# A change to a kernel

A Trainium2 kernel in raw Bass. Each change is traced through the code before it is run; then its result is given, and at the end why.

## The inputs

From the reference program:

~~~python
kernel_name = 'mk_sandwich_d1_jaxref_r2_9a5a61'
~~~

The reference program's inputs, by name, type and shape:

~~~text
L0_attn_x: float32 [2, 4096, 512]
L0_attn_w_qkv: float32 [1536, 512]
L0_attn_w_proj: float32 [512, 512]
L0_attn_b_proj: float32 [512]
L0_ffn_Wq: float32 [512, 512]
L0_ffn_Wk: float32 [512, 512]
L0_ffn_Wv: float32 [512, 512]
L0_ffn_Wqa: float32 [512, 64]
L0_ffn_Wqb: float32 [64, 512]
L0_ffn_Wka: float32 [512, 64]
L0_ffn_Wkb: float32 [64, 512]
L0_ffn_Wg1a: float32 [512, 16]
L0_ffn_Wg1b: float32 [16, 512]
L0_ffn_bg1: float32 [512]
L0_ffn_Wg2a: float32 [512, 16]
L0_ffn_Wg2b: float32 [16, 512]
L0_ffn_bg2: float32 [512]
L0_ffn_We: float32 [512, 4]
L0_ffn_Wga: float32 [512, 64]
L0_ffn_Wgb: float32 [64, 512]
L0_ffn_norm_w: float32 [64]
L0_ffn_Wo: float32 [512, 512]
~~~

## The kernel

This version passes the check below. Parts that the changes do not touch are left out, as marked.

~~~python
import concourse.bass as bass
from concourse import mybir
from contextlib import ExitStack
BATCH, SEQ, C = 2, 4096, 512
P = 128
KT = C // P
TILES = SEQ // P
GT = 4
GROUPS = TILES // GT
H1, D1 = 16, 32
H2, D2 = 8, 64
PAIRS = H2 // 2
NEXP = 4
REGION = 13316
PATHS = 1 + NEXP
LORA, GLR = 64, 16
ROW_G, ROW_ONE = LORA, LORA + 2 * GLR
HALF = P // 2
NORMALIZER = 16.0
EPS = 1e-5
EPS_Z = 1.1920928955078125e-07
W_SCALE = 64.0
QZ_SCALE = 64.0
TINY = 1e-30
LS_SCALE = 16.0
S_SCALE = 8.0
REGION2 = 13056
ACT_SET_LN_EXP = 6
CONSTS = {}
_at = 0
for _name, _n in (("ident", P), ("causal", P), ("centred", P), ("halves", 2), ("blocks", P),
                  ("score", NEXP), ("one_rows", 1),
                  ("take_low", 1), ("take_high", 1)):
    CONSTS[_name] = (_at, _at + _n)
    _at += _n
N_CONSTS = _at
L_COLS = 2 * P + NEXP
def sandwich_kernel(nc, x_d, wqkv_d, wproj_d, bproj_d, wb_d, wl_d, ws_d, wo_d, nw_d, consts_d, out_d):
    f32, f16 = mybir.dt.float32, mybir.dt.float16
    ALU = mybir.AluOpType
    ACT = mybir.ActivationFunctionType
    X = mybir.AxisListType.X
    q_d = nc.dram_tensor("q_cols", [BATCH * TILES, P, KT * P], f32, kind="Internal").ap()
# ... lines 44 to 48 left out
    with ExitStack() as ctx:
        def sb(name, *shape, dt=f32):
            return ctx.enter_context(nc.sbuf_tensor(name, [P, *shape], dt))
# ... lines 52 to 62 left out
        def const(name):
            a, b = CONSTS[name]
            return cst[:, a:b]
        ident, causal, centred, halves = const("ident"), const("causal"), const("centred"), const("halves")
        blocks, score, one_rows = const("blocks"), const("score"), const("one_rows")
# ... lines 68 to 73 left out
        cursor = [0, 0]
        def cut(*shape, own=0, dt=f32):
            n = 1
            for k in shape:
                n *= k
            words = n // 2 if dt == f16 else n
            a = (region, region2)[own][:, cursor[own]:cursor[own] + words]
            cursor[own] += words
            if dt == f16:
                a = a.bitcast(f16)
            if len(shape) == 1:
                return a
            names = "abcd"[:len(shape)]
            return a.rearrange(f"p ({' '.join(names)}) -> p {' '.join(names)}", **dict(zip(names, shape)))
# ... lines 88 to 91 left out
        k16 = cut(2, C, dt=f16)
        assert cursor[0] <= REGION, cursor
        cursor[0] = 0
        moment = cut(KT, C)
        ctxT = cut(KT, P)
        cursor[0] = 2 * GT * C
        w_in = cut(KT, 2 * C)
        cursor[0] = 2 * GT * C
        mix_f = cut(KT, C)
        cursor[0] = 0
        qz, xn = cut(C), cut(2, C, dt=f16)
        xnT, qz16 = cut(2, KT, P, dt=f16), cut(2, KT, P, dt=f16)
        logit_s, lowf = cut(4), cut(2, P)
        low = cut(4, P, dt=f16)
        gch = cut(3 * C)
        logsig = cut(3, C)
        ls16 = gch[:, 0:2 * C].bitcast(f16).rearrange("p (x a b) -> p x a b", x=2, a=2)
        v, vm = cut(2, C), cut(NEXP, C)
        ep1, em1, ep2, em2 = cut(C), cut(C), cut(C), cut(C)
        q1g, k1g, q2g, k2g = ep1, em1, ep2, em2
        kd = cut(C)
        q1T, k1T, q2T, k2T = cut(PAIRS, P), cut(PAIRS, P), cut(PAIRS, P), cut(PAIRS, P)
        assert cursor[0] <= REGION, cursor
        qm = cut(NEXP, PAIRS, P, own=1)
        am1, am2 = cut(2, PAIRS, P, own=1), cut(2, PAIRS, P, own=1)
        state = cut(PAIRS, PATHS, P, own=1)
        carry = cut(PAIRS, PATHS, D2, own=1)
# ... lines 119 to 155 left out
        psum = ctx.enter_context(nc.psum_tensor("psum", [P, 8, 512], f32))
        bank = [psum[:, i, :] for i in range(8)]
        bank16 = [x.bitcast(f16) for x in bank]
        sems = {}
        def S(name):
            if name not in sems:
                sems[name] = ctx.enter_context(nc.semaphore(name))
            return sems[name]
        CREDITS = {
# ... lines 165 to 179 left out
        def cur(n):
            return n + 2
        def prev(n):
            return n + 1
        def loads(n, p):
            return (n - p) * 8 + 16
        def wait_alone(eng, sem, value):
            eng.wait_ge(sem, value)
            eng.nop(nofuse=True)
        def whole(ap):
            return ap.rearrange("p a b -> p (a b)")
        def batches(eng):
            return eng.Fori(0, BATCH)
# ... lines 193 to 195 left out
            def load_tile(u, slot):
                sp.dma_start(x4[:, slot, :], x_t[bass.ds(u, 1), :, :].rearrange("a p c -> (a p) c")).then_inc(S(f"x4{slot}_in"), 16)
            def load(j, p):
                sp.dma_start(xb[:, p, :], x_p[bass.ds(j, 1), p, :, :].rearrange("a p c -> (a p) c")).then_inc(S(f"xb{p}_in"), 16)
                sp.dma_start(qb[:, p, :, :].rearrange("p a b -> p (a b)"),
                             q_p[bass.ds(j, 1), p, :, :].rearrange("a p c -> (a p) c")).then_inc(S(f"qb{p}_in"), 16)
            def store(j, p):
                wait_alone(sp, S("out_ok"), cur(j * 2 + p))
                sp.dma_start(out_p[bass.ds(j, 1), p, :, :].rearrange("a p c -> (a p) c"), ob[:, p, :]).then_inc(S(f"out{p}"), 16)
# ... lines 205 to 237 left out
        def _(pe):
# ... lines 239 to 242 left out
            def mm3(out, lhs, rhs, start, stop):
                mm(out, lhs(0), rhs(0), start=start, stop=False)
                mm(out, lhs(0), rhs(1), start=False, stop=False)
                return mm(out, lhs(1), rhs(0), start=False, stop=stop)
            def den(n, p, ahead=True):
                pe.wait_ge(S(f"qb{p}_in"), loads(n, p))
                if ahead:
                    pe.wait_ge(S("carry_ok"), n)
                for g in range(KT):
                    last = mm(bank[3][:, g * P:(g + 1) * P], kden[:, g, :], qb[:, p, g, :], start=True, stop=True)
                last.then_inc(S("den_pe"), 1)
            def y_mm(n):
                pe.wait_ge(S("qz_ok"), cur(n))
                mm(bank[3], ones16[0:HALF, :], bias16[0:HALF, :], start=True, stop=False)
                for g in range(KT):
                    last = mm3(bank[3], lambda x: qz16[:, x, g, :], lambda x: mix[:, x, g, :], False, g == KT - 1)
                last.then_inc(S("y_pe"), 1)
# ... lines 260 to 278 left out
            def label_bc(n):
                pe.wait_ge(S("labi_ok"), cur(n))
                pe.wait_ge(S("am1_ok"), prev(n))
                mm(bank[0][:, 0:P], ones16[:, :], lab_i[:, :], start=True, stop=True).then_inc(S("rx_pe"), 1)
            def second(out, which, k):
                if which == 1:
                    return mm(out, low[:, 1, :], ws[:, 0, k, :], start=True, stop=True)
                h = slice(0, LORA) if which < 3 else slice(LORA, P)
                mm(out, low[:, which, :], ws[:, 0, k, :], start=True, stop=False)
                return mm(out, low[h, which, :], ws[h, 1, k, :], start=False, stop=True)
            def gates(n):
                pe.wait_ge(S("low_ok"), cur(n))
                pe.wait_ge(S("low0_ok"), cur(n))
                pe.wait_ge(S("am1_ok"), prev(n))
                pe.wait_ge(S("am2_ok"), prev(n))
                for k, which in ((0, 1), (1, 1), (2, 0)):
                    last = second(bank[4 + k], which, k)
                last.then_inc(S("g_pe"), 1)
            def wide(n, where, w0, done):
                for g in range(KT):
                    last = mm3(bank[where], lambda x: xnT[:, x, g, :], lambda x: wb[:, x, g, w0:w0 + C], g == 0, g == KT - 1)
                last.then_inc(S(done), 1)
            def project_v(n):
                pe.wait_ge(S("carry1_ok"), prev(n))
                wide(n, 1, 2 * C, "v_pe")
            def project_k2(n):
                pe.wait_ge(S("v_ok"), cur(n))
                second(bank[1], 3, 4).then_inc(S("k2_pe"), 1)
            def project_k(n):
                pe.wait_ge(S("mb_ok"), cur(n))
                for g in range(KT):
                    mm3(bank[0], lambda x: xnT[:, x, g, :], lambda x: wb[:, x, g, C:2 * C], g == 0, g == KT - 1)
            def project_q(n):
                pe.wait_ge(S("ls_ok"), cur(n))
                second(bank[4], 2, 3)
                wide(n, 5, 0, "q1_pe")
            def cumulate(n):
                pe.wait_ge(S("lsl_ok"), cur(n))
                pe.wait_ge(S("same_ok"), cur(n))
                pe.wait_ge(S("hm_ok"), cur(n))
                pe.wait_ge(S("kd_ok"), cur(n))
                pe.wait_ge(S("carry_ok"), prev(n))
                for gate, weights, done in ((0, centred16[:, :], "cum1_pe"), (1, same_d[:, :], "cum_pe")):
                    mm(bank[1 + gate], weights, ls16[:, 0, gate, :], start=True, stop=False)
                    mm(bank[1 + gate], weights, ls16[:, 1, gate, :], start=False, stop=True).then_inc(S(done), 1)
            def half_sums(n):
                pe.wait_ge(S("e1_ok"), cur(n))
                for pr in range(PAIRS):
# ... lines 327 to 333 left out
            def transposes(n):
                pe.wait_ge(S("sil_ok"), cur(n))
                for src, where, ready in ((q1g, 5, "q1g_ok"), (k1g, 0, "k1g_ok"), (q2g, 4, "q2g_ok"), (k2g, 6, "k2g_ok")):
                    pe.wait_ge(S(ready), cur(n))
                    for g in range(PAIRS):
                        last = nc.tensor.transpose(bank[where][:, g * P:(g + 1) * P], src[:, g * P:(g + 1) * P], ident)
                    last.then_inc(S("tr_pe"), 1)
            def scores(n, path):
                kT, qT, where, k_ready, q_ready = ((k1T, q1T, (0, 5), "k1T_ok", "q1T_ok"), (k2T, q2T, (4, 6), "k2T_ok", "q2T_ok"))[path]
                pe.wait_ge(S(q_ready), cur(n))
                pe.wait_ge(S(k_ready), cur(n))
                for pr in range(PAIRS):
                    for odd in range(2):
                        h = slice(odd * D2, odd * D2 + D2)
                        last = mm(bank[where[odd]][:, pr * P:(pr + 1) * P], kT[h, pr, :], qT[h, pr, :], start=True, stop=True)
                last.then_inc(S("a_pe"), 1)
            def state_products(n, p, ahead):
                pe.wait_ge(S("vm_ok"), cur(n))
                pe.wait_ge(S("exs_ok"), cur(n))
                for pr in range(PAIRS):
                    mm(bank[1][:, pr * P:(pr + 1) * P], k1g[:, pr * P:(pr + 1) * P], v[:, p, pr * P:(pr + 1) * P], start=True, stop=True)
                pe.wait_ge(S("e2_ok"), cur(n))
                if ahead:
                    pe.wait_ge(S("x1_ok"), cur(n + 1))
                for pr in range(PAIRS):
                    for odd in range(2):
                        h = 2 * pr + odd
                        last = mm(psum[odd * D2:odd * D2 + D2, 2 + pr // 2, (pr % 2) * 256:(pr % 2) * 256 + 256],
                                  k2g[:, h * D2:(h + 1) * D2], vm[:, :, h * D2:(h + 1) * D2], start=True, stop=True)
                last.then_inc(S("u_pe"), 1)
            def inter(n):
                pe.wait_ge(S("out_ok"), prev(n))
                pe.wait_ge(S("state_ok"), cur(n))
                pe.wait_ge(S("qm_ok"), cur(n))
                for pr in range(PAIRS):
                    for path in range(PATHS):
                        q = q1T[:, pr, :] if path == 0 else qm[:, path - 1, pr, :]
                        last = mm(bank[7][:, pr * P:(pr + 1) * P], q, state[:, pr, path, :],
                                  start=(pr == 0 and path == 0), stop=False, skip_group_check=True)
                last.then_inc(S("inter_pe"), 1)
            def intra(n, p):
                pe.wait_ge(S("am_ok"), cur(n))
                for pr in range(PAIRS):
                    for odd in range(2):
                        h = 2 * pr + odd
                        last = mm(bank[7][:, h * D2:(h + 1) * D2], am1[:, odd, pr, :], v[:, p, h * D2:(h + 1) * D2],
                                  start=False, stop=True, skip_group_check=True)
                last.then_inc(S("o_pe"), 1)
            def og_transpose(n):
                pe.wait_ge(S("og_ok"), cur(n))
                for g in range(KT):
                    for part in range(2):
                        at = (part * KT + g) * P
                        last = nc.tensor.transpose(bank16[7][:, at:at + P], og16[:, part, g * P:(g + 1) * P], ident16[:, :])
                last.then_inc(S("og_pe"), 1)
            def out_mm(n):
                pe.wait_ge(S("ogT_ok"), cur(n))
                for g in range(KT):
                    last = mm3(bank[7], lambda x: ogT[:, x, g, :], lambda x: wo[:, x, g, :], g == 0, g == KT - 1)
                last.then_inc(S("wo_pe"), 1)
            def step(n, p, front=True, back=True, ahead=True):
                m, mp = n - 1, 1 - p
                if front:
                    low_rank(n)
                    project_v(n)
                    gates(n)
                    project_k2(n)
                    label_bc(n)
                if back:
                    inter(m)
                    intra(m, mp)
                if ahead:
                    den(n + 1, mp)
                if front:
                    project_k(n)
                    project_q(n)
                if back:
                    og_transpose(m)
                if front:
                    cumulate(n)
                if back:
                    out_mm(m)
                if front:
                    half_sums(n)
                if ahead:
                    y_mm(n + 1)
                if front:
                    transposes(n)
# ... lines 422 to 438 left out
                def keys(g, p, t):
                    u = g * GT + t
                    pe.wait_ge(S("xT4_full"), cur(u))
                    pe.wait_ge(S("kl_ok"), prev(u))
                    for k in range(KT):
                        last = mm3(bank[2], lambda x: xT4[:, p, x, k, t * P:(t + 1) * P], lambda x: wqk[:, x, k, C:2 * C],
                                   k == 0, k == KT - 1)
                    last.then_inc(S("k_pe"), 1)
                def queries(g, p, m):
                    if m == 0:
                        pe.wait_ge(S("xT4_full"), g * GT + GT + 1)
                    pe.wait_ge(S("q_read"), g * KT + m + 1)
                    for k in range(KT):
                        last = mm3(bank[3], lambda x: wqk[:, x, k, m * P:(m + 1) * P], lambda x: xT4[:, p, x, k, :],
                                   k == 0, k == KT - 1)
                    last.then_inc(S("q_pe"), 1)
                def moments(g, p, t, first, final):
                    pe.wait_ge(S("kl_ok"), cur(g * GT + t))
                    for j in range(KT):
                        for x, y_, begins, ends in ((0, 0, True, False), (0, 1, False, False), (1, 0, False, True)):
                            last = mm(bank[4 + j], xn8[:, p * GT + t, x * C + j * P:x * C + (j + 1) * P], k16[:, y_, :],
                                      start=first and begins, stop=final and ends, skip_group_check=True)
                    last.then_inc(S("moment_pe"), 1)
                def group(g, p, first=False, ahead=True):
                    for t in range(GT):
                        keys(g, p, t)
                        if ahead:
                            transpose4(g + 1, 1 - p, t)
                        queries(g, p, t)
                        moments(g, p, t, first and t == 0, not ahead and t == GT - 1)
# ... lines 469 to 505 left out
        def _(act):
# ... lines 507 to 511 left out
            for k in range(KT):
                act.wait_ge(S(f"wqk{k}_in"), 16)
                ac(wqk[:, 0, k, :], w_in[:, k, :], ACT.Copy, scale=W_SCALE).then_inc(S("wqk_high"), 1)
            act.wait_ge(S("setup"), 1)
            def rstd_of(n, k, src, eps):
                ac(junk[:, :], src, ACT.Square, accum_out=ss[:, k, :]).then_inc(S(f"ss{k}_ok"), 1)
                act.wait_ge(S(f"ss{k}_ok"), n + 1)
                ac(lnv[:, k, :], ss[:, k, :], ACT.Ln, bias=eps[:, :], scale=1.0 / C).then_inc(S(f"lnv{k}_ok"), 1)
                act.wait_ge(S(f"lnv{k}_ok"), n + 1)
                ac(rstd[:, k, :], lnv[:, k, :], ACT.Exp, scale=-0.5).then_inc(S(f"rstd{k}"), 1)
            def to_cols(n, dst, where, k, done):
                act.wait_ge(S("tr_pe"), n * 4 + 2 + k)
                ac(dst.rearrange("p a b -> p (a b)"), bank[where], ACT.Copy).then_inc(S(done), 1)
            def ahead_centre(n, p):
                act.wait_ge(S(f"xb{p}_in"), loads(n, p))
                ac(junk[:, :], xb[:, p, :], ACT.Copy, scale=1.0 / C, accum_out=xmean[:, :]).then_inc(S("xmean_ok"), 1)
                act.wait_ge(S("xmean_ok"), n + 1)
                ac(xb[:, p, :], xb[:, p, :], ACT.Identity, bias=xmean[:, :], scale=-1.0).then_inc(S("xc_ok"), 1)
            def ahead_norm1(n):
                act.wait_ge(S("y_pe"), cur(n))
                rstd_of(n, 0, bank[3], eps_y)
            def ahead_norm2(n, p):
                act.wait_ge(S("x1_ok"), cur(n))
                rstd_of(n, 1, x1[:, p, :], zero_eps)
                act.wait_ge(S("rstd1"), n + 1)
                act.wait_ge(S("t_pe"), prev(n))
                ac(xn[:, 0], x1[:, p, :], ACT.Copy, scale=rstd[:, 1, :]).then_inc(S("xnh_ok"), 1)
            def ahead_full(n, p):
                act.wait_ge(S("t_pe"), cur(n))
                act.wait_ge(S("q1_pe"), prev(n))
                ac(xnT.rearrange("p x a b -> p (x a b)"), bank16[7], ACT.Copy).then_inc(S("xnT_ok"), 1)
                ac(x1[:, p, :], x1[:, p, :], ACT.Identity, bias=xmean[:, :]).then_inc(S("x1m_ok"), 1)
            def ahead_z(n):
                act.wait_ge(S("den_pe"), cur(n))
                ac(bank[3], bank[3], ACT.Ln, bias=eps_z[:, :]).then_inc(S("zln_ok"), 1)
                act.wait_ge(S("zln_ok"), n + 1)
                ac(bank[3], bank[3], ACT.Exp, scale=-1.0).then_inc(S("z_ok"), 1)
            def front_low(n):
                act.wait_ge(S("low_pe"), cur(n))
                act.wait_ge(S("low_ok"), prev(n))
                ac(lowf[:, 0, :], bank[7][:, 0:P], ACT.Identity, bias=one_rows, scale=1.0 / (W_SCALE * S_SCALE))
                ac(lowf[:, 1, :], bank[7][:, P:2 * P], ACT.Copy, scale=1.0 / (W_SCALE * S_SCALE)).then_inc(S("low1_ok"), 1)
                ac(logit_s, bank[7][:, 2 * P:2 * P + NEXP], ACT.Copy, scale=1.0 / W_SCALE).then_inc(S("low0_ok"), 1)
            def front_router(n):
                act.wait_ge(S("ldiff_ok"), n + 1)
                ac(lexp[:, :], ldiff[:, :], ACT.Exp, accum_out=lsum[:, :]).then_inc(S("lexp_ok"), 1)
            def front_gates(n, part):
                if part == 1:
                    act.wait_ge(S("abs_ok"), cur(n))
                    ac(gch, gch, ACT.Exp, scale=-1.0).then_inc(S("ex_ok"), 1)
                    act.wait_ge(S("ex_ok"), cur(n))
                    ac(gch, gch, ACT.Ln, bias=1.0).then_inc(S("ln_ok"), 1)
                    return
                act.wait_ge(S("g_pe"), cur(n))
                act.wait_ge(S("ls_ok"), prev(n))
                ac(gch, psum[:, 4:7, :].rearrange("p a b -> p (a b)"), ACT.Abs).then_inc(S("abs_ok"), 1)
            def front_sig_high(n):
                act.wait_ge(S("ls_ok"), cur(n))
                ac(ls16[:, 0].rearrange("p a b -> p (a b)"), logsig[:, 0:2, :].rearrange("p a b -> p (a b)"), ACT.Copy,
                   scale=LS_SCALE).then_inc(S("lsh_ok"), 1)
            def front_sig(n):
                ac(logsig[:, 2, :], logsig[:, 2, :], ACT.Exp).then_inc(S("sig_ok"), 1)
            def front_v(n, p):
                act.wait_ge(S("v_pe"), cur(n))
                ac(v[:, p, :], bank[1], ACT.Copy, scale=1.0 / W_SCALE).then_inc(S("v_ok"), 1)
            def front_ke(n):
                act.wait_ge(S("kd_ok"), cur(n))
                ac(kd, kd, ACT.Exp).then_inc(S("ke_ok"), 1)
            def front_exps(n):
                act.wait_ge(S("cum1_pe"), cur(n))
                act.wait_ge(S("tr_pe"), n * 4 + 1)
                act.wait_ge(S("u_pe"), prev(n))
                ac(ep1, bank[1], ACT.Exp, scale=1.0 / LS_SCALE)
                ac(em1, bank[1], ACT.Exp, scale=-1.0 / LS_SCALE).then_inc(S("e1_ok"), 1)
                act.wait_ge(S("cum_pe"), cur(n))
                ac(ep2, bank[2], ACT.Exp, scale=1.0 / LS_SCALE)
                ac(em2, bank[2], ACT.Exp, scale=-1.0 / LS_SCALE).then_inc(S("e2_ok"), 1)
            def front_exs(n, p):
                act.wait_ge(S("sum_pe"), cur(n))
                act.wait_ge(S("state_ok"), prev(n))
                ac(exs[:, p, :, :, :].rearrange("p a b c -> p (a b c)"), bank[1][:, 0:PAIRS * 10], ACT.Exp,
                   scale=1.0 / LS_SCALE).then_inc(S("exs_ok"), 1)
            def front_transposed(n):
                act.wait_ge(S("inter_pe"), prev(n))
                act.wait_ge(S("a_pe"), n * 2 + 1)
                to_cols(n, q1T, 5, 0, "q1T_ok")
                to_cols(n, k1T, 0, 1, "k1T_ok")
            def front_transposed2(n):
                act.wait_ge(S("qm_ok"), prev(n))
                to_cols(n, q2T, 4, 2, "q2T_ok")
                to_cols(n, k2T, 6, 3, "k2T_ok")
            def back_square(n):
                act.wait_ge(S("o_pe"), cur(n))
                act.wait_ge(S("og_ok"), prev(n))
                ac(osq[:, :], bank[7], ACT.Square).then_inc(S("osq_ok"), 1)
            def back_rms(n):
                act.wait_ge(S("oms_ok"), n + 2)
                ac(oln[:, :], oms[:, :], ACT.Ln, bias=zero_eps[:, :], scale=1.0 / D2).then_inc(S("oln_ok"), 1)
                act.wait_ge(S("oln_ok"), n + 1)
                ac(ors[:, :], oln[:, :], ACT.Exp, scale=-0.5).then_inc(S("ors_ok"), 1)
            def back_og(n):
                act.wait_ge(S("og_pe"), cur(n))
                act.wait_ge(S("wo_pe"), prev(n))
                ac(ogT[:, :, :, :].rearrange("p x a b -> p (x a b)"), bank16[7], ACT.Copy).then_inc(S("ogT_ok"), 1)
            def back_norm3(n):
                act.wait_ge(S("wo_pe"), cur(n))
                rstd_of(n, 2, bank[7], eps_scaled)
            def step(n, p, front=True, back=True, ahead=True):
                m = n - 1
                if front:
                    front_low(n)
                    front_v(n, p)
                    front_gates(n, 0)
                    front_router(n)
                    front_gates(n, 1)
                    front_ke(n)
                if ahead:
                    ahead_z(n + 1)
                if back:
                    back_square(m)
                if front:
                    front_sig_high(n)
                if back:
                    back_rms(m)
                if front:
                    front_sig(n)
                if back:
                    back_og(m)
                if front:
                    front_exps(n)
                if back:
                    back_norm3(m)
                if front:
                    front_exs(n, p)
                if ahead:
                    ahead_centre(n + 1, 1 - p)
                    ahead_norm1(n + 1)
                if front:
                    front_transposed(n)
# ... lines 651 to 656 left out
            with batches(act) as b:
                def norm_tile(u):
                    act.wait_ge(S("xmv_ok"), u + 1)
                    ac(lnv1[:, :], mv1[:, 1:2], ACT.Ln, bias=zero_eps[:, :]).then_inc(S("xlnv_ok"), 1)
                    act.wait_ge(S("xlnv_ok"), u + 1)
                    ac(rstd1[:, :], lnv1[:, :], ACT.Exp, scale=-0.5).then_inc(S("xrstd_ok"), 1)
                def full4(g, p, t):
                    act.wait_ge(S("xT4_pe"), cur(g * GT + t))
                    ac(xT4[:, p, :, :, t * P:(t + 1) * P].rearrange("p x k c -> p (x k) c"),
                       bank16[t % 2].rearrange("p (k c) -> p k c", k=2 * KT), ACT.Copy).then_inc(S("xT4_full"), 1)
                def key_high(u):
                    act.wait_ge(S("k_pe"), cur(u))
                    act.wait_ge(S("moment_pe"), prev(u))
                    act.wait_ge(S("kacc_ok"), prev(u))
                    ac(k16[:, 0, :], bank[2], ACT.Relu).then_inc(S("kh_ok"), 1)
                def query(g, m):
                    if m == 0:
                        act.wait_ge(S("q4_out"), g * (16 * GT) + 1)
                    act.wait_ge(S("q_pe"), g * KT + m + 2)
                    ac(q4[:, :, m, :], bank[3].rearrange("p (t c) -> p t c", t=GT), ACT.Relu,
                       scale=1.0 / W_SCALE).then_inc(S("q_read"), 1)
                def high(u, slot, moments_before=None):
                    act.wait_ge(S("xf_ok"), cur(u))
                    if moments_before is not None:
                        act.wait_ge(S("moment_pe"), prev(moments_before))
                    ac(xn8[:, slot, 0:C], xf, ACT.Copy).then_inc(S("xh_ok"), 1)
                def store_q(g):
                    wait_alone(act, S("q_read"), g * KT + KT + 1)
                    for t in range(GT):
                        act.dma_start(q_g[bass.ds(g, 1), t, :, :].rearrange("a p c -> (a p) c"),
                                      q4[:, t, :, :].rearrange("p a b -> p (a b)")).then_inc(S("q4_out"), 16)
# ... lines 688 to 748 left out
            def then_step(instruction):
                instruction.then_inc(S("late_steps"), 1)
                prepared[0] += 1
                pool.wait_ge(S("late_steps"), prepared[0])
            def late(src, dst, scale, by, lo, hi):
                flat_to = dst.rearrange("p x a b -> p x (a b)")
                then_step(nc.gpsimd.tensor_scalar(src[:, lo:hi], src[:, lo:hi], by, scale, ALU.mult, ALU.mult))
                then_step(nc.gpsimd.tensor_scalar(flat_to[:, 0, lo:hi], src[:, lo:hi], 1.0, 1.0, ALU.mult, ALU.mult))
                then_step(nc.gpsimd.tensor_tensor(flat_to[:, 1, lo:hi], src[:, lo:hi], flat_to[:, 0, lo:hi], ALU.subtract))
            def row_sums(w, rows):
                half = C // 2
                tree = fold[:, 0:rows, :]
                then_step(nc.gpsimd.tensor_tensor(tree, w[:, :, 0:half], w[:, :, half:C], ALU.add))
                while half > 1:
                    half //= 2
                    then_step(nc.gpsimd.tensor_tensor(tree[:, :, 0:half], tree[:, :, 0:half], tree[:, :, half:2 * half], ALU.add))
                then_step(nc.gpsimd.tensor_scalar(wsum[:, 0:rows], tree[:, :, 0], 1.0 / C, 1.0, ALU.mult, ALU.mult))
            def centre_rows(w, rows):
                for g in range(rows):
                    then_step(nc.gpsimd.tensor_scalar(w[:, g, :], w[:, g, :], wsum[:, g:g + 1], 1.0, ALU.subtract, ALU.mult))
            def late_bias():
                row_sums(bproj[:, :].unsqueeze(1), 1)
                then_step(nc.gpsimd.tensor_scalar(bproj[:, :], bproj[:, :], wsum[:, 0:1], 2 * W_SCALE, ALU.subtract, ALU.mult))
                then_step(nc.gpsimd.tensor_scalar(bias16[:, :], bproj[:, :], 1.0, 1.0, ALU.mult, ALU.mult))
                low = slice(HALF // 2, HALF)
                then_step(nc.gpsimd.tensor_tensor(bias16[low, :], bproj[low, :], bias16[low, :], ALU.subtract))
# ... lines 775 to 791 left out
            def late_gates():
                gate_rows = ws_in[:, 0:2 * C]
                nc.gpsimd.tensor_scalar(gate_rows, whole(ws[:, 1, 0:2, :]), const("take_low"), 1.0, ALU.mult, ALU.mult)
                then_step(nc.gpsimd.tensor_scalar(whole(ws[:, 0, 0:2, :]), whole(ws[:, 0, 0:2, :]), const("take_high"), 1.0,
                                                  ALU.mult, ALU.mult))
                nc.gpsimd.tensor_tensor(whole(ws[:, 0, 0:2, :]), whole(ws[:, 0, 0:2, :]), gate_rows, ALU.add).then_inc(S("late_split"), 1)
                pool.wait_ge(S("late_split"), 1)
            def centre_projection(b, n):
                if n == 0:
                    wait_alone(pool, S("wproj_in"), b * 16 + 16)
                    row_sums(wproj, KT)
                else:
                    centre_rows(wproj, KT)
                    pool.sem_inc(S("wproj_ok"), 1)
            def load_context_weights():
                pool.dma_start(wv, wqkv_d[:, :, 2 * C:3 * C]).then_inc(S("wv_in"), 16)
                pool.dma_start(wproj, wproj_d).then_inc(S("wproj_in"), 16)
            def add_keys(u):
                pool.wait_ge(S("kl_ok"), cur(u))
                pool.wait_ge(S("kacc_ok"), prev(u))
                nc.gpsimd.tensor_tensor(kacc, kacc, k16, ALU.add).then_inc(S("kacc_ok"), 1)
            def back_qm(n):
                pool.wait_ge(S("q2T_ok"), cur(n))
                pool.wait_ge(S("mb_ok"), cur(n))
                pool.wait_ge(S("state_ok"), cur(n))
                pool.wait_ge(S("inter_pe"), prev(n))
                for e in range(NEXP):
                    last = nc.gpsimd.tensor_tensor(qm[:, e, :, :], q2T, mb[:, e, :].unsqueeze(1).to_broadcast([P, PAIRS, P]), ALU.mult)
                last.then_inc(S("qm_ok"), 1)
            def back_am(n):
                pool.wait_ge(S("am2_ok"), cur(n))
                pool.wait_ge(S("am1_ok"), cur(n))
                nc.gpsimd.tensor_tensor(am1[:, :, :, :], am1[:, :, :, :], am2[:, :, :, :], ALU.add).then_inc(S("am_ok"), 1)
            def front_vm(n, p):
                pool.wait_ge(S("v_ok"), cur(n))
                pool.wait_ge(S("hm_ok"), cur(n))
                wait_alone(pool, S("u_pe"), prev(n))
                for e in range(NEXP):
                    last = nc.gpsimd.tensor_scalar(vm[:, e, :], v[:, p, :], m4[:, e:e + 1], 1.0, ALU.mult, ALU.mult)
                last.then_inc(S("vm_ok"), 1)
            def front_k2(n):
                pool.wait_ge(S("kfac_ok"), n + 1)
                nc.gpsimd.tensor_tensor(kd.rearrange("p (h d) -> p h d", h=H2), kd.rearrange("p (h d) -> p h d", h=H2),
                                        kfac[:, :].unsqueeze(2).to_broadcast([P, H2, D2]), ALU.mult).then_inc(S("kr_ok"), 1)
                pool.wait_ge(S("e2_ok"), cur(n))
                pool.wait_ge(S("kr_ok"), cur(n))
                nc.gpsimd.tensor_tensor(k2g, kd, em2, ALU.mult).then_inc(S("k2g_ok"), 1)
# ... lines 839 to 850 left out
            def step(n, p, front=True, back=True):
                if back:
                    back_qm(n - 1)
                    back_am(n - 1)
                if front:
                    front_vm(n, p)
                    front_k2(n)
                    front_state(n)
# ... lines 859 to 883 left out
        def _(dve):
# ... lines 885 to 903 left out
            def flat(ap):
                return ap.rearrange("p a b -> p (a b)")
            def heads(ap):
                return ap.rearrange("p (h d) -> p h d", h=H2)
            def wide(ap, n):
                return ap.unsqueeze(2).to_broadcast([ap.shape[0], ap.shape[1], n])
            def split(n, dst, src, high, done):
                ve.tensor_copy(dst[:, 0], src).then_inc(S(high), 1)
                dve.wait_ge(S(high), n + 1)
                ve.tensor_tensor(dst[:, 1], src, dst[:, 0], ALU.subtract).then_inc(S(done), 1)
            def ahead_residual(n, p, again=True):
                if again:
                    dve.wait_ge(S("out_ok"), n)
                dve.wait_ge(S("rstd0"), n + 1)
                dve.wait_ge(S("xc_ok"), cur(n))
                ve.scalar_tensor_tensor(x1[:, p, :], bank[3], rstd[:, 0, :], xb[:, p, :], ALU.mult, ALU.subtract).then_inc(S("x1_ok"), 1)
            def ahead_low(n, p):
                dve.wait_ge(S("xnh_ok"), cur(n))
                ve.scalar_tensor_tensor(xn[:, 1], x1[:, p, :], rstd[:, 1, :], xn[:, 0], ALU.mult, ALU.subtract).then_inc(S("xn_ok"), 1)
            def back_masks(n):
                dve.wait_ge(S("a_pe"), n * 2 + 2)
                dve.wait_ge(S("o_pe"), prev(n))
                for odd in range(2):
                    last = ve.tensor_tensor(am1[:, odd, :, :], bank[(0, 5)[odd]].rearrange("p (a b) -> p a b", a=PAIRS),
                                            causal.unsqueeze(1).to_broadcast([P, PAIRS, P]), ALU.mult)
                last.then_inc(S("am1_ok"), 1)
            def back_masks2(n):
                dve.wait_ge(S("a_pe"), n * 2 + 3)
                dve.wait_ge(S("am_ok"), prev(n))
                for odd in range(2):
                    last = ve.tensor_tensor(am2[:, odd, :, :], bank[(4, 6)[odd]].rearrange("p (a b) -> p a b", a=PAIRS),
                                            same_c[:, :].unsqueeze(1).to_broadcast([P, PAIRS, P]), ALU.mult)
                last.then_inc(S("am2_ok"), 1)
            def back_carry1(n):
                dve.wait_ge(S("u_pe"), cur(n))
                dve.wait_ge(S("state_ok"), cur(n))
                for odd in range(2):
                    h = slice(odd * D2, odd * D2 + D2)
                    last = ve.tensor_tensor(carry[h, :, 0, :], bank[1][h, :].rearrange("p (a b) -> p a b", a=PAIRS)[:, :, h],
                                            state[h, :, 0, h], ALU.add)
                last.then_inc(S("carry1_ok"), 1)
            def back_carry(n):
                for odd in range(2):
                    h = slice(odd * D2, odd * D2 + D2)
                    last = ve.tensor_tensor(carry[h, :, 1:PATHS, :], psum[h, 2:4, :].rearrange("p a (r e d) -> p (a r) e d", r=2, e=NEXP),
                                            state[h, :, 1:PATHS, h], ALU.add)
                last.then_inc(S("carry_ok"), 1)
            def front_low(n):
                dve.wait_ge(S("low1_ok"), cur(n))
                dve.wait_ge(S("q1_pe"), prev(n))
                up, down = slice(0, LORA), slice(LORA, P)
                g, g_low, g_copy = slice(ROW_G, ROW_ONE), slice(0, 2 * GLR), slice(2 * GLR, 4 * GLR)
                ve.tensor_copy(low[up, 0:4:2, :], lowf[up, :, :])
                ve.tensor_copy(low[down, 1:4:2, :], lowf[down, :, :])
                ve.tensor_copy(low[g_copy, 1, :], lowf[g, 0, :]).then_inc(S("lowh_ok"), 1)
                dve.wait_ge(S("lowh_ok"), n + 1)
                ve.tensor_tensor(low[g_low, 1, :], lowf[g, 0, :], low[g, 1, :], ALU.subtract)
                ve.tensor_tensor(low[down, 0:4:2, :], lowf[up, :, :], low[up, 0:4:2, :], ALU.subtract)
                ve.tensor_tensor(low[up, 3, :], lowf[down, 1, :], low[down, 3, :], ALU.subtract).then_inc(S("low_ok"), 1)
            def front_router(n):
                dve.wait_ge(S("low0_ok"), cur(n))
                ve.reduce_max(lmax[:, :], logit_s, X).then_inc(S("lmax_ok"), 1)
                dve.wait_ge(S("lmax_ok"), n + 1)
                ve.tensor_scalar(ldiff[:, :], logit_s, lmax[:, :], None, ALU.subtract).then_inc(S("ldiff_ok"), 1)
                dve.wait_ge(S("ldiff_ok"), n + 1)
                ve.scalar_tensor_tensor(lscore[:, :], ldiff[:, :], 0.0, score, ALU.is_equal, ALU.mult).then_inc(S("lscore_ok"), 1)
                dve.wait_ge(S("lscore_ok"), n + 1)
                ve.reduce_max(lab[:, :], lscore[:, :], X).then_inc(S("lab_ok"), 1)
                dve.wait_ge(S("lab_ok"), n + 1)
                dve.wait_ge(S("rx_pe"), prev(n))
                ve.tensor_scalar(lab_i[:, :], ident, lab[:, :], None, ALU.mult).then_inc(S("labi_ok"), 1)
                dve.wait_ge(S("vm_ok"), prev(n))
                ve.tensor_scalar(m4[:, :], score, lab[:, :], None, ALU.is_equal).then_inc(S("m4_ok"), 1)
                dve.wait_ge(S("m4_ok"), n + 1)
                dve.wait_ge(S("sum_pe"), prev(n))
                ve.tensor_tensor(hm[:, :, :], wide(m4[:, :], 2), halves.unsqueeze(1).to_broadcast([P, NEXP, 2]), ALU.mult).then_inc(S("hm_ok"), 1)
            def front_prob(n):
                dve.wait_ge(S("lexp_ok"), cur(n))
                ve.reciprocal(rr[:, :], lsum[:, :]).then_inc(S("rr_ok"), 1)
                dve.wait_ge(S("rr_ok"), n + 1)
                ve.tensor_scalar(rq[:, :], rr[:, :], D2 ** -0.5, None, ALU.mult).then_inc(S("rq_ok"), 1)
            def front_masks(n):
                dve.wait_ge(S("rx_pe"), cur(n))
# ... lines 987 to 994 left out
            def front_logsig(n):
                dve.wait_ge(S("ln_ok"), cur(n))
                dve.wait_ge(S("sum_pe"), prev(n))
                dve.wait_ge(S("sil_ok"), prev(n))
                ve.scalar_tensor_tensor(flat(logsig), psum[:, 4:7, :].rearrange("p a b -> p (a b)"), 0.0, gch,
                                        ALU.min, ALU.subtract).then_inc(S("ls_ok"), 1)
            def front_sil(n, p):
                dve.wait_ge(S("sig_ok"), cur(n))
                ve.tensor_tensor(sil[:, p, :], bank[6], logsig[:, 2, :], ALU.mult).then_inc(S("sil_ok"), 1)
            def front_lslow(n):
                dve.wait_ge(S("lsh_ok"), n + 1)
                ve.scalar_tensor_tensor(flat(ls16[:, 1]), flat(logsig[:, 0:2, :]), LS_SCALE, flat(ls16[:, 0]),
                                        ALU.mult, ALU.subtract).then_inc(S("lsl_ok"), 1)
            def front_kmax(n):
                dve.wait_ge(S("k2_pe"), cur(n))
                ve.reduce_max(kmax[:, :], heads(bank[1]), X).then_inc(S("kmax_ok"), 1)
            def front_kdiff(n):
                dve.wait_ge(S("kmax_ok"), n + 1)
                dve.wait_ge(S("kr_ok"), prev(n))
                dve.wait_ge(S("k2g_ok"), prev(n))
                ve.tensor_tensor(heads(kd), heads(bank[1]), wide(kmax[:, :], D2), ALU.subtract).then_inc(S("kd_ok"), 1)
            def front_kfac(n):
                dve.wait_ge(S("ke_ok"), cur(n))
                ve.reduce_sum(ksum[:, :], heads(kd), X).then_inc(S("ksum_ok"), 1)
                dve.wait_ge(S("ksum_ok"), n + 1)
                ve.reciprocal(krec[:, :], ksum[:, :]).then_inc(S("krec_ok"), 1)
                dve.wait_ge(S("krec_ok"), n + 1)
                ve.tensor_scalar(kfac[:, :], krec[:, :], rr[:, :], None, ALU.mult).then_inc(S("kfac_ok"), 1)
            def front_gated_1(n):
                dve.wait_ge(S("e1_ok"), cur(n))
                dve.wait_ge(S("q1_pe"), cur(n))
                ve.scalar_tensor_tensor(q1g, bank[5], D2 ** -0.5 / W_SCALE, ep1, ALU.mult, ALU.mult).then_inc(S("q1g_ok"), 1)
                ve.scalar_tensor_tensor(k1g, bank[0], 1.0 / W_SCALE, em1, ALU.mult, ALU.mult).then_inc(S("k1g_ok"), 1)
            def front_gated_q2(n):
                dve.wait_ge(S("e2_ok"), cur(n))
                dve.wait_ge(S("rq_ok"), n + 1)
                ve.scalar_tensor_tensor(q2g, bank[4], rq[:, :], ep2, ALU.mult, ALU.mult).then_inc(S("q2g_ok"), 1)
            def front_decay(n, p):
                dve.wait_ge(S("exs_ok"), cur(n))
                dve.wait_ge(S("state_ok"), prev(n))
                ve.tensor_tensor(decay[:, :, :], exs[:, 1 - p, :, :, 1], exs[:, p, :, :, 0], ALU.mult).then_inc(S("decay_ok"), 1)
            def ahead_qz(n, p):
                dve.wait_ge(S("z_ok"), cur(n))
                for g in range(KT):
                    last = ve.scalar_tensor_tensor(qz[:, g * P:(g + 1) * P], qb[:, p, g, :], ksum_q[:, g:g + 1],
                                                   bank[3][:, g * P:(g + 1) * P], ALU.mult, ALU.mult)
                last.then_inc(S("qzf_ok"), 1)
            def ahead_qz_split(n):
                dve.wait_ge(S("qzf_ok"), n + 1)
                dve.wait_ge(S("y_pe"), prev(n))
                split(n, qz16.rearrange("p x a b -> p x (a b)"), qz[:, :], "qzh_ok", "qz_ok")
            def back_norm(n):
                dve.wait_ge(S("osq_ok"), cur(n))
                ve.reduce_sum(oms[:, :], heads(osq[:, :]), X).then_inc(S("oms_ok"), 1)
            def back_normed(n, p):
                dve.wait_ge(S("ors_ok"), n + 1)
                ve.tensor_tensor(heads(og[:, :]), heads(bank[7]), wide(ors[:, :], D2), ALU.mult).then_inc(S("on_ok"), 1)
            def back_gated(n, p):
                dve.wait_ge(S("on_ok"), cur(n))
                ve.tensor_tensor(og[:, :], og[:, :], sil[:, p, :], ALU.mult).then_inc(S("ogf_ok"), 1)
            def back_split(n):
                dve.wait_ge(S("ogf_ok"), n + 1)
                dve.wait_ge(S("og_pe"), prev(n))
                split(n, og16[:, :, :], og[:, :], "ogh_ok", "og_ok")
            def back_out(n, p):
                dve.wait_ge(S(f"out{p}"), (n - p) * 8 + 1)
                dve.wait_ge(S("rstd2"), n + 1)
                dve.wait_ge(S("x1m_ok"), cur(n))
                ve.scalar_tensor_tensor(ob[:, p, :], bank[7], rstd[:, 2, :], x1[:, p, :], ALU.mult, ALU.add).then_inc(S("out_ok"), 1)
            def step(n, p, front=True, back=True, ahead=True):
                m, mp = n - 1, 1 - p
                if back:
                    back_masks(m)
                    back_carry1(m)
                    back_masks2(m)
                if front:
                    front_low(n)
                    front_router(n)
                if back:
                    back_carry(m)
                if front:
                    front_masks(n)
                    front_kmax(n)
                    front_kdiff(n)
                    front_prob(n)
                    front_logsig(n)
                if ahead:
                    ahead_qz(n + 1, mp)
                if back:
                    back_norm(m)
                if front:
                    front_lslow(n)
                if back:
                    back_normed(m, mp)
                    back_gated(m, mp)
                    back_split(m)
                if front:
                    front_kfac(n)
                    front_sil(n, p)
                if ahead:
                    ahead_qz_split(n + 1)
                if front:
                    front_gated_1(n)
                    front_gated_q2(n)
                if back:
                    back_out(m, mp)
                if front:
                    front_decay(n, p)
                if ahead:
                    ahead_residual(n + 1, mp)
                    ahead_low(n + 1, mp)
            with batches(dve) as b:
                dve.wait_ge(S("out_ok"), b * TILES + 1)
                def tile_stats(g, t):
                    u = g * GT + t
                    dve.wait_ge(S(f"x4{t}_in"), g * 16 + 16)
                    ve.bn_stats(st1[:, :], x4[:, t, :]).then_inc(S("xst_ok"), 1)
                    wait_alone(dve, S("xst_ok"), u + 1)
                    ve.bn_aggr(mv1[:, :], st1[:, :]).then_inc(S("xmv_ok"), 1)
                def tile_normed(g, p, t):
                    u = g * GT + t
                    dve.wait_ge(S("xrstd_ok"), u + 1)
                    ve.tensor_scalar(xf, x4[:, t, :], mv1[:, 0:1], rstd1[:, :], ALU.subtract, ALU.mult).then_inc(S("xf_ok"), 1)
                    dve.wait_ge(S("xf_ok"), cur(u))
                    dve.wait_ge(S("xh_ok"), cur(u))
                    ve.tensor_tensor(xn8[:, p * GT + t, C:2 * C], xf, xn8[:, p * GT + t, 0:C], ALU.subtract).then_inc(S("xn8_ok"), 1)
                def key_low(u):
                    dve.wait_ge(S("kh_ok"), cur(u))
                    ve.scalar_tensor_tensor(k16[:, 1, :], bank[2], 0.0, k16[:, 0, :], ALU.max, ALU.subtract).then_inc(S("kl_ok"), 1)
                def group(g, p, ahead=True, more=True):
                    for t in range(GT):
                        now = g * GT + t
# ... lines 1127 to 1180 left out
def layouts(i):
    import numpy as np
    def tiles(w):
        return np.ascontiguousarray(w.reshape(w.shape[0] // P, P, w.shape[1]).transpose(1, 0, 2))
    a = {k: np.asarray(v) for k, v in i.items()}
    low = np.zeros((C, L_COLS), np.float32)
# ... lines 1187 to 1193 left out
    for gate, (w, bias) in enumerate((("L0_ffn_Wg1b", "L0_ffn_bg1"), ("L0_ffn_Wg2b", "L0_ffn_bg2"))):
# ... lines 1195 to 1201 left out
    def put(name, value):
        lo, hi = CONSTS[name]
        cst[:value.shape[0], lo:hi] = value
# ... lines 1205 to 1214 left out
    return {
# ... lines 1216 to 1223 left out
        "nw": np.ascontiguousarray(np.tile(a["L0_ffn_norm_w"], 2)[:, None]),
        "consts": cst,
    }
def kernel(**inputs):
# ... lines 1228 to 1232 left out
    args = [nc.dram_tensor(f"{n}_in", a.shape, mybir.dt.from_np(a.dtype), kind="ExternalInput").ap() for n, a in arrays.items()]
    out = nc.dram_tensor("out_rows", (BATCH * SEQ, C), mybir.dt.float32, kind="ExternalOutput").ap()
# ... lines 1235 to 1238 left out
~~~

## The check

Each version is built for the chip and then run in the instruction-level simulator with its race detector on. The run must end, and the outputs must be finite and agree with the reference within bounds. A version can fail by a data race, a semaphore race, a deadlock, NaN or inf, wrong values, a read of memory that it has not written, or a refusal by the build. The simulator fills memory that was never written with NaN and refuses most reads of bytes that still belong to an earlier tile.

## Change 1, to the kernel above

~~~diff
--- before.py
+++ after.py
@@ -11,7 +11,7 @@
 H2, D2 = 8, 64
 PAIRS = H2 // 2
 NEXP = 4
-REGION = 13316
+REGION = 13060
 PATHS = 1 + NEXP
 LORA, GLR = 64, 16
 ROW_G, ROW_ONE = LORA, LORA + 2 * GLR
@@ -24,6 +24,7 @@
 TINY = 1e-30
 LS_SCALE = 16.0
 S_SCALE = 8.0
+LOW_SCALE = 1.0 / (W_SCALE * S_SCALE)
 REGION2 = 13056
 ACT_SET_LN_EXP = 6
 CONSTS = {}
@@ -101,7 +102,7 @@
         cursor[0] = 0
         qz, xn = cut(C), cut(2, C, dt=f16)
         xnT, qz16 = cut(2, KT, P, dt=f16), cut(2, KT, P, dt=f16)
-        logit_s, lowf = cut(4), cut(2, P)
+        logit_s = cut(4)
         low = cut(4, P, dt=f16)
         gch = cut(3 * C)
         logsig = cut(3, C)
@@ -308,9 +309,10 @@
                 pe.wait_ge(S("mb_ok"), cur(n))
                 for g in range(KT):
                     mm3(bank[0], lambda x: xnT[:, x, g, :], lambda x: wb[:, x, g, C:2 * C], g == 0, g == KT - 1)
-            def project_q(n):
+            def project_q2(n):
                 pe.wait_ge(S("ls_ok"), cur(n))
                 second(bank[4], 2, 3)
+            def project_q1(n):
                 wide(n, 5, 0, "q1_pe")
             def cumulate(n):
                 pe.wait_ge(S("lsl_ok"), cur(n))
@@ -351,7 +353,10 @@
                 pe.wait_ge(S("vm_ok"), cur(n))
                 pe.wait_ge(S("exs_ok"), cur(n))
                 for pr in range(PAIRS):
-                    mm(bank[1][:, pr * P:(pr + 1) * P], k1g[:, pr * P:(pr + 1) * P], v[:, p, pr * P:(pr + 1) * P], start=True, stop=True)
+                    for odd in range(2):
+                        h = 2 * pr + odd
+                        mm(psum[odd * D2:odd * D2 + D2, 1, pr * D2:(pr + 1) * D2],
+                           k1g[:, h * D2:(h + 1) * D2], v[:, p, h * D2:(h + 1) * D2], start=True, stop=True)
                 pe.wait_ge(S("e2_ok"), cur(n))
                 if ahead:
                     pe.wait_ge(S("x1_ok"), cur(n + 1))
@@ -402,11 +407,13 @@
                 if back:
                     inter(m)
                     intra(m, mp)
+                if front:
+                    project_k(n)
+                    project_q2(n)
                 if ahead:
                     den(n + 1, mp)
                 if front:
-                    project_k(n)
-                    project_q(n)
+                    project_q1(n)
                 if back:
                     og_transpose(m)
                 if front:
@@ -548,9 +555,12 @@
                 ac(bank[3], bank[3], ACT.Exp, scale=-1.0).then_inc(S("z_ok"), 1)
             def front_low(n):
                 act.wait_ge(S("low_pe"), cur(n))
-                act.wait_ge(S("low_ok"), prev(n))
-                ac(lowf[:, 0, :], bank[7][:, 0:P], ACT.Identity, bias=one_rows, scale=1.0 / (W_SCALE * S_SCALE))
-                ac(lowf[:, 1, :], bank[7][:, P:2 * P], ACT.Copy, scale=1.0 / (W_SCALE * S_SCALE)).then_inc(S("low1_ok"), 1)
+                act.wait_ge(S("q1_pe"), prev(n))
+                up, down = slice(0, LORA), slice(LORA, P)
+                parts = bank[7][:, 0:2 * P].rearrange("p (x c) -> p x c", x=2)
+                ac(low[up, 0:4:2, :], parts[up], ACT.Copy, scale=LOW_SCALE)
+                ac(low[down, 1, :], parts[down, 0, :], ACT.Identity, bias=one_rows[down, :], scale=LOW_SCALE)
+                ac(low[down, 3, :], parts[down, 1, :], ACT.Copy, scale=LOW_SCALE).then_inc(S("low1_ok"), 1)
                 ac(logit_s, bank[7][:, 2 * P:2 * P + NEXP], ACT.Copy, scale=1.0 / W_SCALE).then_inc(S("low0_ok"), 1)
             def front_router(n):
                 act.wait_ge(S("ldiff_ok"), n + 1)
@@ -625,8 +635,6 @@
                     front_router(n)
                     front_gates(n, 1)
                     front_ke(n)
-                if ahead:
-                    ahead_z(n + 1)
                 if back:
                     back_square(m)
                 if front:
@@ -635,6 +643,8 @@
                     back_rms(m)
                 if front:
                     front_sig(n)
+                if ahead:
+                    ahead_z(n + 1)
                 if back:
                     back_og(m)
                 if front:
@@ -939,7 +949,7 @@
                 dve.wait_ge(S("state_ok"), cur(n))
                 for odd in range(2):
                     h = slice(odd * D2, odd * D2 + D2)
-                    last = ve.tensor_tensor(carry[h, :, 0, :], bank[1][h, :].rearrange("p (a b) -> p a b", a=PAIRS)[:, :, h],
+                    last = ve.tensor_tensor(carry[h, :, 0, :], bank[1][h, 0:PAIRS * D2].rearrange("p (a b) -> p a b", a=PAIRS),
                                             state[h, :, 0, h], ALU.add)
                 last.then_inc(S("carry1_ok"), 1)
             def back_carry(n):
@@ -950,16 +960,14 @@
                 last.then_inc(S("carry_ok"), 1)
             def front_low(n):
                 dve.wait_ge(S("low1_ok"), cur(n))
-                dve.wait_ge(S("q1_pe"), prev(n))
                 up, down = slice(0, LORA), slice(LORA, P)
                 g, g_low, g_copy = slice(ROW_G, ROW_ONE), slice(0, 2 * GLR), slice(2 * GLR, 4 * GLR)
-                ve.tensor_copy(low[up, 0:4:2, :], lowf[up, :, :])
-                ve.tensor_copy(low[down, 1:4:2, :], lowf[down, :, :])
-                ve.tensor_copy(low[g_copy, 1, :], lowf[g, 0, :]).then_inc(S("lowh_ok"), 1)
-                dve.wait_ge(S("lowh_ok"), n + 1)
-                ve.tensor_tensor(low[g_low, 1, :], lowf[g, 0, :], low[g, 1, :], ALU.subtract)
-                ve.tensor_tensor(low[down, 0:4:2, :], lowf[up, :, :], low[up, 0:4:2, :], ALU.subtract)
-                ve.tensor_tensor(low[up, 3, :], lowf[down, 1, :], low[down, 3, :], ALU.subtract).then_inc(S("low_ok"), 1)
+                parts = bank[7][:, 0:2 * P].rearrange("p (x c) -> p x c", x=2)
+                minus = (ALU.mult, ALU.subtract)
+                ve.scalar_tensor_tensor(low[down, 0:4:2, :], parts[up], LOW_SCALE, low[up, 0:4:2, :], *minus)
+                ve.scalar_tensor_tensor(low[g_low, 1, :], parts[g, 0, :], LOW_SCALE, low[g, 1, :], *minus)
+                ve.tensor_scalar(low[g_copy, 1, :], parts[g, 0, :], LOW_SCALE, None, ALU.mult)
+                ve.scalar_tensor_tensor(low[up, 3, :], parts[down, 1, :], LOW_SCALE, low[down, 3, :], *minus).then_inc(S("low_ok"), 1)
             def front_router(n):
                 dve.wait_ge(S("low0_ok"), cur(n))
                 ve.reduce_max(lmax[:, :], logit_s, X).then_inc(S("lmax_ok"), 1)
@@ -1078,8 +1086,6 @@
                     front_kdiff(n)
                     front_prob(n)
                     front_logsig(n)
-                if ahead:
-                    ahead_qz(n + 1, mp)
                 if back:
                     back_norm(m)
                 if front:
@@ -1092,6 +1098,7 @@
                     front_kfac(n)
                     front_sil(n, p)
                 if ahead:
+                    ahead_qz(n + 1, mp)
                     ahead_qz_split(n + 1)
                 if front:
                     front_gated_1(n)
~~~

### Trace

**1. The hunks.**
- `REGION` falls by 256 words; `LOW_SCALE` is added; `lowf` is removed.
- PE: `project_q` splits into `project_q2` (bank 4, waits `ls_ok`) and `project_q1` (bank 5, increments `q1_pe`).
- PE `state_products`: path-0 products go to `psum[odd*64:+64, 1, pr*64:+64]`.
- PE `step`: order becomes `project_k`, `project_q2`, `den(n+1)`, `project_q1`.
- ACT `front_low`: the `low_ok` wait becomes `q1_pe prev(n)`; ACT writes f16 `low` straight from bank 7.
- ACT `step`: `ahead_z` moves after `front_sig`.
- DVE `back_carry1` reads `bank[1][h, 0:256]`.
- DVE `front_low`: drops the `q1_pe` and `lowh_ok` waits; reads bank 7.
- DVE `step`: `ahead_qz` moves just before `ahead_qz_split`.

**2. Space.** Old phase-2 cuts in words: 512+512+512+512+4+256+256+1536+1536+1024+2048+2048+512+2048 = 13316, equal to the old `REGION`. Without `lowf`: 13060 words (52240 bytes), so that assert holds exactly. `w_in` ends at 4096+4096 = 8192. The first layout (lines 88 to 91) is left out. Buffers after `logit_s` shift down 256 words; the aliases printed keep their form.

**3. Bank 7, ACT against DVE.** ACT issues, in order:
- three activations into `low`, the third with `.then_inc(S("low1_ok"), 1)`;
- then `ac(logit_s, bank[7][:, 2 * P:2 * P + NEXP], ...).then_inc(S("low0_ok"), 1)`, a read of bank 7 columns 256..259 on partitions 0..127.

DVE `front_low` has one wait, `dve.wait_ge(S("low1_ok"), cur(n))`. It then reads `parts[up]` (partitions 0..63, columns 0..255), `parts[g, 0, :]` twice (partitions 64..95) and `parts[down, 1, :]` (64..127), all in bank 7.

Does anything keep those reads from ACT's fourth instruction? At n=0, `low1_ok` reaches 2 when the third activation completes, and `low0_ok` reaches 2 only after the fourth. DVE's wait on `low0_ok` sits in `front_router`, after the four reads. In the other direction, ACT's fourth instruction waits on nothing. The calls that precede `front_low` on DVE (`back_masks`, `back_carry1`, `back_masks2` of m) wait on `a_pe`, `o_pe prev`, `u_pe`, `state_ok`, `am_ok prev`, all from earlier steps. The pattern repeats at n=15 (`low1_ok` 17 within the batch) and n=31 (33).

The Trainium skill's "PSUM — Partial Sum Buffer" states that two engines on the same bank and quadrant at once collide, a ScalarE read against a VectorE read included, even on disjoint columns. ACT covers all four quadrants, so each DVE read shares one. In the old code DVE read `lowf` in SBUF and ACT was the only reader here. Finding: an unordered ACT/DVE pair on bank 7 in the first front step.

**4. Bank 7, DVE against PE.** The next printed PE write to bank 7 is `inter(m)`, with `start=True` at pr=0. Before it PE runs `gates(n)`, which has `pe.wait_ge(S("low_ok"), cur(n))` and `pe.wait_ge(S("low0_ok"), cur(n))`. `low_ok` rides on DVE's last bank 7 read. Those two waits hold PE back. `low_rank`, the writer, is left out.

**5. `low`, who writes what.**
- ACT writes `low[up,0]`, `low[up,2]`, `low[down,1]`, `low[down,3]`.
- DVE writes `low[down,0]`, `low[down,2]`, `low[0:32,1]`, `low[32:64,1]`, `low[up,3]`. With `low[up,2]` and the rest, all 4 slices × 128 partitions are written.
- DVE reads `low[up,0:4:2]`, `low[g,1]`, `low[down,3]`: all ACT's, behind `low1_ok`. No DVE instruction reads what a DVE neighbour writes, so the lost `lowh_ok` wait guarded nothing that remains.
- PE readers of tile n-1: `gates`, `project_k2`, `project_q2`. All precede `project_q1(n-1)`, and matmuls complete in program order per the Trainium skill's "TensorE: Matmul & The Clock Gate". `act.wait_ge(S("q1_pe"), prev(n))` therefore covers ACT's writes, and DVE's follow through `low1_ok`.
- The dropped `low_ok prev(n)` wait: PE's `gates(n-1)` waited `low_ok cur(n-1)` before `q1_pe` rose, so DVE's reads of n-1 are over.

The SBUF side of `low` is ordered by that chain.

**6. Operand legality and values.** Each new `scalar_tensor_tensor` has one PSUM tensor input and one SBUF input, and writes f16 into SBUF. In `parts[up]` with `low[up,...]` both start at partition 0; `parts[g]` with `low[g]` and `parts[down]` with `low[down]` both start at 64. `one_rows[down, :]` starts at 64 like its input. Shapes [64,2,128], [32,128], [64,128] match. The bias is no longer applied on rows `up` or in DVE's rows 64..95; `ROW_ONE` = 96 lies outside both, but the contents of `one_rows` are set in left-out lines.

**7. `state_products` and `back_carry1`.** pr=0, odd=0: h=0, output partitions 0..63, columns 0..63, operands `k1g[:, 0:64]`, `v[:, p, 0:64]`. pr=3, odd=1: h=7, partitions 64..127, columns 192..255, operands 448..511. These are the diagonal blocks the old code sliced out. Each matmul is a closed group; `start=True` clears bits, not data. `back_carry1` reads columns 0..255 as [64,4,64], all written, after `u_pe cur(n)`. Correct.

**8. PE reorder, possible cycle.** `project_q2(n)` waits `ls_ok cur(n)` before `den(n+1)`. DVE `front_logsig(n)` needs `ln_ok cur(n)`, which ACT gives in `front_gates(n, 1)` without `den_pe`. `ahead_z(n+1)` waits `den_pe`, which needs `mb_ok` (`front_masks`, partly left out), `ls_ok` and `carry_ok`, all earlier on DVE. ACT's `back_og(m)` waits `og_pe`, which needs DVE `back_split(m)`; that needs `ors_ok` from `back_rms(m)`, ahead of `ahead_z`. `cumulate(n)` needs `lsl_ok`, from `lsh_ok`, also ahead. `ahead_qz` needs `z_ok`, which needs no later DVE work. No cycle forms.

**9. Bank 3.** `den` → `den_pe` → `ahead_z` → `z_ok` → `ahead_qz` → `qz_ok` → `y_mm`. The chain keeps its waits, and `den` keeps `carry_ok`.

**10. `ahead_qz` beside `ahead_qz_split`.** `dve.wait_ge(S("qzf_ok"), n + 1)` separates the write of `qz` from its read. `q1_pe cur(n)` still implies bank 4 and bank 0 are complete for `front_gated_1` and `front_gated_q2`, since both projections precede `project_q1`.

**11. Weighing.** Steps 4 to 10 close on printed waits. Step 3 stays open: DVE's new bank 7 reads wait on `low1_ok` only, while ACT's `logit_s` read of the same bank and quadrants follows that increment. No semaphore orders the pair on any schedule, and it first arises at n=0 of the first batch. The check should report a PSUM bank conflict, a data race.

Verdict before the run: it fails with a data race (chance of passing: 10 in 100).

### Result

The version failed with a data race.

~~~text
PsumBankConflict: PSUM bank conflict (core 0): DVE READ(psum) and the earlier Activation READ(psum) both use PSUM bank 7, partitions 0-31, and nothing orders them: the earlier instruction is Activation instruction #251 and engine DVE is only synchronized with Activation instructions through #250.
Prior Instruction I-2932 : ACT Activation out=[dt.float32@region_set+2048:[[13060, 128], [1, 4]]] in=[dt.float32@psum_set+3840:[[4096, 128], [1, 4]], 0, 0.015625, 0] func=ActivationFunctionType.Copy  update:S[low0_ok]++1
Current Instruction I-4484 : DVE TensorScalarPtr wait:S[low1_ok]>=R[DVE_tmp_4466] out=[dt.float16@region_set+1675784:[[26120, 64], [256, 2], [1, 128]]] in=[dt.float32@psum_set+3584:[[4096, 64], [1, 256]], 0.001953125, dt.float16@region_set+4104:[[26120, 64], [256, 2], [1, 128]]] op0=AluOpType.mult reverse0=False op1=AluOpType.subtract reverse1=False apply_transpose=False is_tensor_scalar_addr=False is_scalar_tensor_tensor=True is_tensor_tensor_scan=False negate_second_output=False 
~~~

## Trying a fix

Step 3 found this pair. Activation instruction #251 (I-2932) is the `logit_s` copy that raises `low0_ok`. I-4484 is DVE's first bank 7 read in `front_low`, and its wait on `low1_ok` reaches only #250. A wait on `low0_ok` there covers the last Activation read.

~~~diff
--- before.py
+++ after.py
@@ -961,4 +961,5 @@
             def front_low(n):
                 dve.wait_ge(S("low1_ok"), cur(n))
+                dve.wait_ge(S("low0_ok"), cur(n))
                 up, down = slice(0, LORA), slice(LORA, P)
                 g, g_low, g_copy = slice(ROW_G, ROW_ONE), slice(0, 2 * GLR), slice(2 * GLR, 4 * GLR)
~~~

All four DVE reads of bank 7 now follow the completion of `logit_s`. ACT waits for nothing between the `low1_ok` and `low0_ok` increments, so no cycle arises, and `front_router` already used the same count of `low0_ok`. No space changes. The remaining risk is a second fault behind this first stop, in the moved steps or where left-out `low_rank` and `one_rows` lines matter; the printed waits make that unlikely. Chance of passing: 87 in 100.

The patched version passed the check.

The run confirms that the `low0_ok` wait closes the reported conflict and that nothing behind it fails the check; the patched version was not run on a chip. It cures the fault. All four DVE reads now start after the `logit_s` read, so that overlap is given up, while the rest of the change stays. Issuing the `logit_s` read ahead of the activation that raises `low1_ok` is another place to mend.

## Why change 1 failed

The deciding rule comes from the Trainium skill's "PSUM — Partial Sum Buffer": two engines must not use one bank and quadrant at once, even read against read on disjoint columns. The `logit_s` line stood last in the original kernel too. It was safe there because DVE read `lowf` in SBUF, not bank 7.

On a chip (not run), an overlap of the two reads would raise `PSUM_COLLISION`, status 1004, and could return wrong data.

The trace in hindsight. Step 3 decided it.

The values 2, 17 and 33 in step 3 equal `cur(n)` at n=0, 15 and 31; that the semaphores reach them likely rests on the left-out `CREDITS`. Step 11's "first arises at n=0" is likely, but the message names no tile. Steps 2, 4, 6 and 8 touched left-out lines: the first layout, `low_rank`, `one_rows`, `front_masks`. The patched version keeps `REGION`, the dropped biases, the new `state_products` and the PE order, and it passed, which settles those doubts for the simulator only. The trace named no second fault, and none showed.

To carry over. When a change gives a second engine a new access to a PSUM bank, list every access the first engine makes to that bank and quadrant, on any columns. Check that waits put each of them before or after the new access. Where one awaited increment is to cover several earlier accesses, it must not sit on an instruction ahead of the last of those.
